# A change to a kernel

A Trainium2 kernel in Tile for eight cores. Each change is traced through the code before it is run; then its result is given, and at the end why.

## The inputs

From the reference program:

~~~python
kernel_name = 'mk_rec_standalone_d1_rec_9f20fc'
def setup_float32(seed: int = 0):
    np.random.seed(seed)
    _w = jnp.asarray
    def _rec_inputs():
        import jax
        import jax.numpy as jnp
        _rk = jax.random.key(0)
        r_sparse_embedding = -9.29491e-06 + 0.100016 * jax.random.normal(jax.random.fold_in(_rk, 1), (1024, 39, 64), jnp.float32)
        return r_sparse_embedding
    r_sparse_embedding = _rec_inputs()
    def _L0_rec_setup():
        import jax, jax.numpy as jnp
        import numpy as np
        B, F, E = (2048, 39, 64)
        HID = [64, 64, 64]
        def _cin_layer(Xk, X0, W, b):
            O = W.shape[0]
            Hk, Fdim = (Xk.shape[1], X0.shape[1])
            Wr = W.reshape(O, Hk, Fdim)
            return jnp.einsum('bhe,bfe,ohf->boe', Xk, X0, Wr) + b[None, :, None]
        key = jax.random.key(0)
        ks = jax.random.split(key, 10)
        x = jax.random.normal(ks[0], (B, F, E), dtype=jnp.float32) * 0.1
        in0, in12 = (F * F, F * HID[0])
        W0 = jax.random.normal(ks[1], (HID[0], in0), dtype=jnp.float32) * 0.02
        b0 = jnp.zeros((HID[0],), dtype=jnp.float32)
        W1 = jax.random.normal(ks[2], (HID[1], in12), dtype=jnp.float32) * 0.02
        b1 = jnp.zeros((HID[1],), dtype=jnp.float32)
        W2 = jax.random.normal(ks[3], (HID[2], in12), dtype=jnp.float32) * 0.02
        b2 = jnp.zeros((HID[2],), dtype=jnp.float32)
        fc_w = jax.random.normal(ks[4], (1, sum(HID)), dtype=jnp.float32) * 0.05
        fc_b = jnp.zeros((1,), dtype=jnp.float32)
        return {'sparse_embedding': x, 'W0': W0, 'b0': b0, 'W1': W1, 'b1': b1, 'W2': W2, 'b2': b2, 'fc_w': fc_w, 'fc_b': fc_b}
    _L0_rec_all = _L0_rec_setup()
    _L0_rec_in = {k: v for k, v in _L0_rec_all.items() if k in ('W0', 'b0', 'W1', 'b1', 'W2', 'b2', 'fc_w', 'fc_b', )}
    del _L0_rec_all
    return {
        "r_sparse_embedding": r_sparse_embedding,
        "L0_rec_W0": _L0_rec_in["W0"],
        "L0_rec_b0": _L0_rec_in["b0"],
        "L0_rec_W1": _L0_rec_in["W1"],
        "L0_rec_b1": _L0_rec_in["b1"],
        "L0_rec_W2": _L0_rec_in["W2"],
        "L0_rec_b2": _L0_rec_in["b2"],
        "L0_rec_fc_w": _L0_rec_in["fc_w"],
        "L0_rec_fc_b": _L0_rec_in["fc_b"],
    }
def setup_inputs():
    return {k: jnp.asarray(v).astype(jnp.bfloat16) for k, v in setup_float32(0).items()}
~~~

## The kernel

This version passes the check below.

~~~python
import concourse.bass as bass
from concourse import mybir
from concourse.masks import make_identity
BF = mybir.dt.bfloat16
F32 = mybir.dt.float32
MUL = mybir.AluOpType.mult
ADD = mybir.AluOpType.add
AF = mybir.ActivationFunctionType
AX = mybir.AxisListType
F, E, H = 39, 64, 64
NB = 128
N = NB * E
NC = 8
W = N // NC
HW = W // 2
SH = [(0, 0, 0), (22, 28, 34), (7, 16, 25), (3, 18, 33)]
PAIRS = [(0, 1), (0, 2), (0, 3), (1, 2), (1, 3), (2, 3)]
XR = 78
R3 = 3 * F
def input_shard_spec():
    return {"r_sparse_embedding": (("core_a", "core_b", "hbm"), None, None)}
def kernel(tc, ins, outs):
    nc = tc.nc
    x = ins["r_sparse_embedding"]
    W0, W1, W2 = ins["L0_rec_W0"], ins["L0_rec_W1"], ins["L0_rec_W2"]
    b0, b1, b2 = ins["L0_rec_b0"], ins["L0_rec_b1"], ins["L0_rec_b2"]
    fcw_d, fcb_d = ins["L0_rec_fc_w"], ins["L0_rec_fc_b"]
    out = outs[0]
    xv = x.rearrange("b f e -> f b e")
    xd = nc.dram_tensor("xd", [XR, N], BF)
    xdt = xd[:].tensor
    def xrows(first, step, stacks, c0, cols):
        return bass.AP(tensor=xdt, offset=first * N + c0, ap=[[step * N, stacks], [N, F], [1, cols]])
    with (
        tc.sbuf_pool(name="const", bufs=1) as cp,
        tc.sbuf_pool(name="res", bufs=1) as rp,
        tc.sbuf_pool(name="work", bufs=3) as wp,
        tc.psum_pool(name="ps", bufs=7) as pp,
        tc.psum_pool(name="pf", bufs=1) as pf,
    ):
        w0f = cp.tile([H, F * F], BF, name="w0f")
        nc.scalar.dma_start(out=w0f[:], in_=W0[:, :])
        w2f = cp.tile([H, H * F], BF, name="w2f")
        nc.scalar.dma_start(out=w2f[:], in_=W2[:, :])
        w1f = cp.tile([H, H * F], BF, name="w1f")
        nc.scalar.dma_start(out=w1f[:], in_=W1[:, :])
        fcw = cp.tile([H, 3], BF, name="fcw")
        nc.gpsimd.dma_start(out=fcw[:], in_=fcw_d[:, :].rearrange("a (l o) -> o (a l)", o=H), allow_slow_non_contiguous=True)
        bv = cp.tile([H, 3], BF, name="bv")
        for i, b in enumerate((b0, b1, b2)):
            nc.gpsimd.dma_start(out=bv[:, i : i + 1], in_=b[:].unsqueeze(1))
        fcb = cp.tile([1, 1], BF, name="fcb")
        nc.gpsimd.dma_start(out=fcb[:], in_=fcb_d[:].unsqueeze(1))
        ident = cp.tile([128, 128], BF, name="ident")
        make_identity(nc, ident[:])
        identf = cp.tile([128, 128], F32, name="identf")
        nc.vector.tensor_copy(identf[:], ident[:])
        sel = cp.tile([128, 2], BF, name="sel")
        nc.vector.memset(sel[:], 0.0)
        nc.vector.memset(sel[0:64, 0:1], 1.0)
        nc.vector.memset(sel[64:128, 1:2], 1.0)
        self_ = cp.tile([128, 2], F32, name="self_")
        nc.vector.tensor_copy(self_[:], sel[:])
        warm = cp.tile([1, 2], F32, name="warm")
        nc.scalar.activation(warm[0:1, 0:1], self_[0:1, 0:1], AF.Square)
        T, Y, V = [], [], []
        for c in range(NC):
            T.append(rp.tile([R3, 4, W], BF, name=f"T{c}"))
            Y.append(rp.tile([118, W], BF, name=f"Y{c}"))
            V.append(rp.tile([F, W], BF, name=f"V{c}"))
        for c in range(NC):
            nc.gpsimd.memset(Y[c][96:118, :], 1.0)
        nb = W // E
        for c in range(NC):
            c0 = c * W
            xc = xv[:, c * nb : (c + 1) * nb, :]
            t = T[c]
            if c == 0:
                nc.sync.dma_start(out=xd[0:F, c0 : c0 + W].rearrange("f (b e) -> f b e", e=E), in_=xc)
                nc.sync.dma_start(out=xd[F : 2 * F, c0 : c0 + W].rearrange("f (b e) -> f b e", e=E), in_=xc)
                nc.sync.dma_start(out=t[:, 0, :], in_=xrows(0, 0, 3, c0, W))
            else:
                nc.sync.dma_start(out=t[0:F, 0, :].rearrange("f (b e) -> f b e", e=E), in_=xc)
                src = t[0:F, 0, :]
                pitch = src.ap[0][0]
                nc.sync.dma_start(
                    out=bass.AP(tensor=xdt, offset=c0, ap=[[N, F], [F * N, 2], [1, W]]),
                    in_=bass.AP(tensor=src.tensor, offset=src.offset, ap=[[pitch, F], [0, 2], [1, W]]),
                )
                nc.sync.dma_start(out=t[F:R3, 0, :], in_=xrows(0, 0, 2, c0, W))
            for i in (1, 2, 3):
                s = SH[i]
                nc.sync.dma_start(out=t[:, i, :], in_=xrows(s[0], s[1] - s[0], 3, c0, W))
            nc.sync.dma_start(out=V[c][:], in_=xd[13 : 13 + F, c0 : c0 + W])
            nc.sync.dma_start(out=Y[c][39:64, :], in_=xd[0:25, c0 : c0 + W])
            nc.sync.dma_start(out=Y[c][103:117, :], in_=xd[25:39, c0 : c0 + W])
        xn = cp.tile([NB, F, E], BF, name="xn")
        nc.sync.dma_start(out=xn[:], in_=x[:, :, :])
        def pack(S, PW, L, lin, name):
            st = S[:].tensor
            pitch = S[:].ap[0][0]
            o0 = S[:].offset
            nc.vector.tensor_copy(S[:, 39:58, 0:39], S[:, 0:19, 0:39])
            D = cp.tile([H, 19, 77], BF, name="D" + name)
            nc.vector.tensor_tensor(
                D[:, :, 0:39],
                bass.AP(tensor=st, offset=o0 + 1, ap=[[pitch, H], [1, 19], [60, 39]]),
                bass.AP(tensor=st, offset=o0 + 59, ap=[[pitch, H], [59, 19], [60, 39]]),
                ADD,
            )
            nc.vector.tensor_copy(D[:, :, 39:77], D[:, :, 0:38])
            n = 0
            for t, (i, k) in enumerate(PAIRS):
                for j in range(3):
                    d = (SH[k][j] - SH[i][j]) % F
                    a = SH[i][j] % F
                    if d > 19:
                        d, a = F - d, SH[k][j] % F
                    dst, srcv = PW[:, t, F * j : F * j + F], D[:, d - 1, a : a + F]
                    if n % 3 == 0:
                        nc.scalar.copy(dst, srcv)
                    else:
                        nc.vector.tensor_copy(dst, srcv)
                    n += 1
            nc.vector.tensor_copy(PW[:, 6, 0:39], D[:, 12, 0:39])
            nc.vector.tensor_copy(
                PW[:, 6, 64:103], bass.AP(tensor=st, offset=o0, ap=[[pitch, H], [60, 39]])
            )
            if lin:
                nc.vector.tensor_copy(PW[:, 6, 39:64], S[:, 0:25, 58])
                nc.vector.tensor_copy(PW[:, 6, 103:117], S[:, 25:39, 58])
            ps = pp.tile([128, 7, H], BF, name="pw" + name, tag="a")
            for t in range(7):
                rows = 118 if t == 6 else R3
                nc.tensor.transpose(ps[0:rows, t, :], PW[:, t, 0:rows], ident[0:H, 0:H])
            nc.vector.tensor_copy(L[0:R3, 0:6, :], ps[0:R3, 0:6, :])
            nc.vector.tensor_copy(L[:, 6, :], ps[0:118, 6, :])
        PWq = cp.tile([H, 7, 128], BF, name="PWq")
        PWr = cp.tile([H, 7, 128], BF, name="PWr")
        nc.vector.memset(PWq[:], 0.0)
        nc.vector.memset(PWr[:], 0.0)
        Lq = cp.tile([118, 7, H], BF, name="Lq")
        Lr = cp.tile([118, 7, H], BF, name="Lr")
        Sq = cp.tile([H, 58, 59], BF, name="Sq")
        w0v = w0f[:].rearrange("o (f g) -> o f g", g=F)
        nc.vector.tensor_copy(Sq[:, 0:39, 0:39], w0v)
        nc.vector.tensor_copy(Sq[:, 0:39, 39:58], w0v[:, :, 0:19])
        nc.vector.tensor_copy(PWq[:, 6, 117:118], bv[:, 0:1])
        pack(Sq, PWq, Lq, False, "q")
        vt = pp.tile([F, H], F32, name="vt", tag="a")
        for h in range(H):
            nc.tensor.matmul(vt[:, h : h + 1], lhsT=w2f[:, F * h : F * h + F], rhs=fcw[:, 2:3], start=True, stop=True)
        vts = cp.tile([F, H], BF, name="vts")
        nc.vector.tensor_copy(vts[:], vt[:])
        vp = pp.tile([H, F], BF, name="vp", tag="a")
        nc.tensor.transpose(vp[:], vts[:], ident[0:F, 0:F])
        Vx = cp.tile([H, 59], BF, name="Vx")
        nc.vector.tensor_copy(Vx[:, 0:39], vp[:])
        nc.vector.tensor_copy(Vx[:, 39:58], vp[:, 0:19])
        nc.vector.tensor_copy(Vx[:, 58:59], fcw[:, 1:2])
        w1t = cp.tile([H, F, H], BF, name="w1t")
        w1v = w1f[:].rearrange("h (k f) -> h f k", f=F)
        nc.scalar.copy(w1t[:, 0:20, :], w1v[:, 0:20, :])
        nc.vector.tensor_copy(w1t[:, 20:39, :], w1v[:, 20:39, :])
        Sr = cp.tile([H, 58, 59], BF, name="Sr")
        for g in range(5):
            n = min(8, F - 8 * g)
            qp = pp.tile([H, 8, 59], F32, name=f"qp{g}", tag="a")
            for i in range(n):
                nc.tensor.matmul(qp[:, i, :], lhsT=w1t[:, 8 * g + i, :], rhs=Vx[:], start=True, stop=True)
            if g % 2:
                nc.scalar.copy(Sr[:, 8 * g : 8 * g + n, :], qp[:, 0:n, :])
            else:
                nc.vector.tensor_copy(Sr[:, 8 * g : 8 * g + n, :], qp[:, 0:n, :])
        nc.vector.tensor_copy(PWr[:, 6, 117:118], fcw[:, 0:1])
        pack(Sr, PWr, Lr, True, "r")
        b1r = cp.tile([H, 128], BF, name="b1r")
        nc.vector.tensor_copy(b1r[:], bv[:, 1:2].to_broadcast([H, 128]))
        cb = pp.tile([128, F], F32, name="cb", tag="a")
        nc.tensor.matmul(cb[:], lhsT=b1r[:], rhs=Vx[:, 0:39], start=True, stop=True)
        cbs = cp.tile([128, F], F32, name="cbs")
        nc.vector.tensor_copy(cbs[:], cb[:])
        kp = pp.tile([1, 1], F32, name="kp", tag="a")
        nc.tensor.matmul(kp[:], lhsT=bv[:, 1:2], rhs=fcw[:, 1:2], start=True, stop=False)
        nc.tensor.matmul(kp[:], lhsT=bv[:, 2:3], rhs=fcw[:, 2:3], start=False, stop=True)
        fcbf = cp.tile([1, 1], F32, name="fcbf")
        nc.vector.tensor_copy(fcbf[:], fcb[:])
        kst = cp.tile([1, 1], F32, name="kst")
        nc.vector.tensor_scalar(kst[:], kp[:], float(E), fcbf[0:1, 0:1], MUL, ADD)
        fin = pf.tile([128, 64], F32, name="fin")
        for c in range(NC):
            t = T[c]
            P = wp.tile([R3, 6, W], BF, name="P")
            for n, (i, k) in enumerate(PAIRS):
                nc.vector.tensor_tensor(P[:, n, :], t[:, i, :], t[:, k, :], MUL)
            nc.gpsimd.tensor_tensor(Y[c][0:F, :], t[0:F, 0, :], V[c][:], MUL)
            nc.scalar.activation(Y[c][64:103, :], t[0:F, 0, :], AF.Square)
            sb = []
            for nm, L in (("q", Lq), ("r", Lr)):
                ps = pp.tile([128, HW], F32, name="m" + nm, tag="a")
                for n in range(7):
                    for hf in range(2):
                        cs = slice(hf * HW, hf * HW + HW)
                        if n < 6:
                            lhsT, rhs = L[0:R3, n, :], P[:, n, cs]
                        else:
                            lhsT, rhs = L[:, 6, :], Y[c][:, cs]
                        nc.tensor.matmul(ps[64 * hf : 64 * hf + 64, :], lhsT=lhsT, rhs=rhs, start=n == 0, stop=n == 6)
                s = wp.tile([128, HW], BF, name="s" + nm)
                nc.scalar.copy(s[:], ps[:])
                sb.append(s)
            pr = wp.tile([128, HW], BF, name="pr")
            eng = nc.gpsimd if c < NC - 1 else nc.vector
            eng.tensor_tensor(pr[:], sb[0][:], sb[1][:], MUL)
            for k in range(HW // 128):
                nc.tensor.matmul(
                    fin[:, c * 8 + k : c * 8 + k + 5 : 4], lhsT=pr[:, 128 * k : 128 * k + 128], rhs=sel[:], start=True, stop=True
                )
        xs = cp.tile([NB, F], F32, name="xs")
        nc.vector.tensor_reduce(xs[:], xn[:], AX.X, ADD)
        nc.vector.tensor_tensor(xs[:], xs[:], cbs[:], MUL)
        yl = cp.tile([NB, 1], F32, name="yl")
        nc.vector.tensor_reduce(yl[:], xs[:], AX.X, ADD)
        fs = cp.tile([128, 64], F32, name="fs")
        nc.vector.tensor_copy(fs[:], fin[:])
        yp = pp.tile([1, NB], F32, name="yp", tag="a")
        nc.tensor.matmul(yp[:], lhsT=yl[:], rhs=identf[:], start=True, stop=False)
        nc.tensor.matmul(yp[:, 0:128:2], lhsT=self_[:, 0:1], rhs=fs[:], start=False, stop=False)
        nc.tensor.matmul(yp[:, 1:128:2], lhsT=self_[:, 1:2], rhs=fs[:], start=False, stop=True)
        mine = cp.tile([1, NB], BF, name="mine")
        nc.vector.tensor_scalar(mine[:], yp[:], kst[0:1, 0:1], None, ADD)
        every = cp.tile([1, 8, NB], BF, name="every")
        with tc.collective(replica_groups=[list(range(8))], shared_outs=[every[:]], sems=1) as cc:
            (recv,) = cc.sems
            cc.remote_dma_broadcast_einops(every[:], mine[:], remote_sem=recv, repeat="R p f -> S p R f")
            cc.wait_inc(recv, 16, acquire=[every[:]])
        nc.sync.dma_start(out=out[:, :].rearrange("(r b) o -> o r b", r=8), in_=every[:])
~~~

## The check

Each version is built for the chip and then run in the instruction-level simulator with its race detector on. The run must end, and the outputs must be finite and agree with the reference within bounds. A version can fail by a data race, a semaphore race, a deadlock, NaN or inf, wrong values, a read of memory that it has not written, or a refusal by the build. The simulator fills memory that was never written with NaN and refuses most reads of bytes that still belong to an earlier tile. Tile gives a tile its slot at its first write; tiles of one tag take their slots in the order in which the code first writes them, while other ready work may be reordered; a deadlock over slots is found when the kernel is built.

## Change 1, to the kernel above

~~~diff
--- before.py
+++ after.py
@@ -10,13 +10,27 @@
 F, E, H = 39, 64, 64
 NB = 128
 N = NB * E
-NC = 8
-W = N // NC
-HW = W // 2
+CH = [512, 512, 1024, 2048, 2048, 2048]
+C0 = [sum(CH[:i]) for i in range(len(CH))]
+SUB = [(c, o, min(1024, w)) for c, w in enumerate(CH) for o in range(0, w, 1024)]
+NS = len(SUB)
 SH = [(0, 0, 0), (22, 28, 34), (7, 16, 25), (3, 18, 33)]
-PAIRS = [(0, 1), (0, 2), (0, 3), (1, 2), (1, 3), (2, 3)]
+PAIRS = [(0, 1), (1, 2), (0, 2), (0, 3), (1, 3), (2, 3)]
+R3 = 3 * F
 XR = 78
-R3 = 3 * F
+def pack_runs(i, k):
+    pos = []
+    for j in range(3):
+        d, a = (SH[k][j] - SH[i][j]) % F, SH[i][j]
+        if d > 19:
+            d, a = F - d, SH[k][j]
+        pos.append((d, a))
+    (d0, a0), (d1, a1), (d2, a2) = pos
+    if d1 - d0 == d2 - d1 and a1 - a0 == a2 - a1:
+        return [(0, 3, d0, a0, d1 - d0, a1 - a0)]
+    if (d1 - d0) * 77 + a1 - a0 >= 0:
+        return [(0, 2, d0, a0, d1 - d0, a1 - a0), (2, 1, d2, a2, 0, 0)]
+    return [(0, 1, d0, a0, 0, 0), (1, 2, d1, a1, d2 - d1, a2 - a1)]
 def input_shard_spec():
     return {"r_sparse_embedding": (("core_a", "core_b", "hbm"), None, None)}
 def kernel(tc, ins, outs):
@@ -27,211 +41,302 @@
     fcw_d, fcb_d = ins["L0_rec_fc_w"], ins["L0_rec_fc_b"]
     out = outs[0]
     xv = x.rearrange("b f e -> f b e")
-    xd = nc.dram_tensor("xd", [XR, N], BF)
-    xdt = xd[:].tensor
-    def xrows(first, step, stacks, c0, cols):
-        return bass.AP(tensor=xdt, offset=first * N + c0, ap=[[step * N, stacks], [N, F], [1, cols]])
+    xds = [nc.dram_tensor(f"xd{c}", [XR, w], BF) for c, w in enumerate(CH)]
+    def xrows(c, dims, first):
+        w = CH[c]
+        return bass.AP(tensor=xds[c][:].tensor, offset=first * w, ap=[[s * w, n] for s, n in dims] + [[1, w]])
     with (
         tc.sbuf_pool(name="const", bufs=1) as cp,
         tc.sbuf_pool(name="res", bufs=1) as rp,
         tc.sbuf_pool(name="work", bufs=3) as wp,
         tc.psum_pool(name="ps", bufs=7) as pp,
         tc.psum_pool(name="pf", bufs=1) as pf,
+        tc.manual_schedule(),
     ):
-        w0f = cp.tile([H, F * F], BF, name="w0f")
-        nc.scalar.dma_start(out=w0f[:], in_=W0[:, :])
-        w2f = cp.tile([H, H * F], BF, name="w2f")
-        nc.scalar.dma_start(out=w2f[:], in_=W2[:, :])
-        w1f = cp.tile([H, H * F], BF, name="w1f")
-        nc.scalar.dma_start(out=w1f[:], in_=W1[:, :])
-        fcw = cp.tile([H, 3], BF, name="fcw")
-        nc.gpsimd.dma_start(out=fcw[:], in_=fcw_d[:, :].rearrange("a (l o) -> o (a l)", o=H), allow_slow_non_contiguous=True)
-        bv = cp.tile([H, 3], BF, name="bv")
-        for i, b in enumerate((b0, b1, b2)):
-            nc.gpsimd.dma_start(out=bv[:, i : i + 1], in_=b[:].unsqueeze(1))
-        fcb = cp.tile([1, 1], BF, name="fcb")
-        nc.gpsimd.dma_start(out=fcb[:], in_=fcb_d[:].unsqueeze(1))
-        ident = cp.tile([128, 128], BF, name="ident")
-        make_identity(nc, ident[:])
-        identf = cp.tile([128, 128], F32, name="identf")
-        nc.vector.tensor_copy(identf[:], ident[:])
-        sel = cp.tile([128, 2], BF, name="sel")
-        nc.vector.memset(sel[:], 0.0)
-        nc.vector.memset(sel[0:64, 0:1], 1.0)
-        nc.vector.memset(sel[64:128, 1:2], 1.0)
-        self_ = cp.tile([128, 2], F32, name="self_")
-        nc.vector.tensor_copy(self_[:], sel[:])
-        warm = cp.tile([1, 2], F32, name="warm")
-        nc.scalar.activation(warm[0:1, 0:1], self_[0:1, 0:1], AF.Square)
-        T, Y, V = [], [], []
-        for c in range(NC):
-            T.append(rp.tile([R3, 4, W], BF, name=f"T{c}"))
-            Y.append(rp.tile([118, W], BF, name=f"Y{c}"))
-            V.append(rp.tile([F, W], BF, name=f"V{c}"))
-        for c in range(NC):
-            nc.gpsimd.memset(Y[c][96:118, :], 1.0)
-        nb = W // E
-        for c in range(NC):
-            c0 = c * W
-            xc = xv[:, c * nb : (c + 1) * nb, :]
-            t = T[c]
-            if c == 0:
-                nc.sync.dma_start(out=xd[0:F, c0 : c0 + W].rearrange("f (b e) -> f b e", e=E), in_=xc)
-                nc.sync.dma_start(out=xd[F : 2 * F, c0 : c0 + W].rearrange("f (b e) -> f b e", e=E), in_=xc)
-                nc.sync.dma_start(out=t[:, 0, :], in_=xrows(0, 0, 3, c0, W))
+        V, G, A, SP = nc.vector, nc.gpsimd, nc.scalar, nc.sync
+        T = [rp.tile([128, 4, w], BF, name=f"T{c}") for c, w in enumerate(CH)]
+        Y = [rp.tile([103, 2, w], BF, name=f"Y{c}") for c, w in enumerate(CH)]
+        def x_xd(c):
+            for r in (0, F):
+                SP.dma_start(
+                    out=xds[c][r : r + F, :].rearrange("f (b e) -> f b e", e=E),
+                    in_=xv[:, C0[c] // E : (C0[c] + CH[c]) // E, :],
+                )
+        def x_T(c):
+            SP.dma_start(
+                out=T[c][0:F, 0, :].rearrange("f (b e) -> f b e", e=E),
+                in_=xv[:, C0[c] // E : (C0[c] + CH[c]) // E, :],
+            )
+        def T_xd(c):
+            src = T[c][0:F, 0, :]
+            w = CH[c]
+            SP.dma_start(
+                out=bass.AP(tensor=xds[c][:].tensor, offset=0, ap=[[w, F], [F * w, 2], [1, w]]),
+                in_=bass.AP(tensor=src.tensor, offset=src.offset, ap=[[src.ap[0][0], F], [0, 2], [1, w]]),
+            )
+        def xd_T(c, first):
+            if first:
+                SP.dma_start(out=T[c][0:R3, 0, :], in_=xrows(c, [(0, 3), (1, F)], 0))
             else:
-                nc.sync.dma_start(out=t[0:F, 0, :].rearrange("f (b e) -> f b e", e=E), in_=xc)
-                src = t[0:F, 0, :]
-                pitch = src.ap[0][0]
-                nc.sync.dma_start(
-                    out=bass.AP(tensor=xdt, offset=c0, ap=[[N, F], [F * N, 2], [1, W]]),
-                    in_=bass.AP(tensor=src.tensor, offset=src.offset, ap=[[pitch, F], [0, 2], [1, W]]),
-                )
-                nc.sync.dma_start(out=t[F:R3, 0, :], in_=xrows(0, 0, 2, c0, W))
+                SP.dma_start(out=T[c][F:R3, 0, :], in_=xrows(c, [(0, 2), (1, F)], 0))
             for i in (1, 2, 3):
                 s = SH[i]
-                nc.sync.dma_start(out=t[:, i, :], in_=xrows(s[0], s[1] - s[0], 3, c0, W))
-            nc.sync.dma_start(out=V[c][:], in_=xd[13 : 13 + F, c0 : c0 + W])
-            nc.sync.dma_start(out=Y[c][39:64, :], in_=xd[0:25, c0 : c0 + W])
-            nc.sync.dma_start(out=Y[c][103:117, :], in_=xd[25:39, c0 : c0 + W])
+                if i == 2:
+                    SP.dma_start(out=T[c][R3:128, 0:3, :], in_=xrows(c, [(1, 11), (13, 3)], 0))
+                SP.dma_start(out=T[c][0:R3, i, :], in_=xrows(c, [(s[1] - s[0], 3), (1, F)], s[0]))
+            SP.dma_start(out=Y[c][0:6, 0, :], in_=xrows(c, [(13, 3), (1, 2)], 11))
+            SP.dma_start(out=Y[c][0:6, 1, :], in_=xrows(c, [(13, 3), (1, 2)], 24))
+        w0f = cp.tile([H, F * F], BF, name="w0f")
+        w2f = cp.tile([H, H * F], BF, name="w2f")
+        w1f = cp.tile([H, H * F], BF, name="w1f")
+        fcw = cp.tile([H, 3], BF, name="fcw")
+        bv = cp.tile([H, 3], BF, name="bv")
+        fcb = cp.tile([1, 1], BF, name="fcb")
         xn = cp.tile([NB, F, E], BF, name="xn")
-        nc.sync.dma_start(out=xn[:], in_=x[:, :, :])
-        def pack(S, PW, L, lin, name):
-            st = S[:].tensor
-            pitch = S[:].ap[0][0]
-            o0 = S[:].offset
-            nc.vector.tensor_copy(S[:, 39:58, 0:39], S[:, 0:19, 0:39])
-            D = cp.tile([H, 19, 77], BF, name="D" + name)
-            nc.vector.tensor_tensor(
+        x_xd(0)
+        SP.dma_start(out=w0f[:], in_=W0[:, :])
+        SP.dma_start(out=w2f[:], in_=W2[:, :])
+        G.dma_start(out=fcw[:], in_=fcw_d[:, :].rearrange("a (l o) -> o (a l)", o=H), allow_slow_non_contiguous=True)
+        G.dma_start(out=bv[:, 0:1], in_=b0[:].unsqueeze(1))
+        x_T(1)
+        warm = cp.tile([1, 2], F32, name="warm")
+        V.memset(warm[:], 1.0)
+        A.activation(warm[0:1, 0:1], warm[0:1, 1:2], AF.Square)
+        ident = cp.tile([128, 128], BF, name="ident")
+        G.memset(T[0][96:128, 3, :], 1.0)
+        make_identity(nc, ident[:])
+        PWq = cp.tile([H, 7, 128], BF, name="PWq")
+        PWr = cp.tile([H, 7, 128], BF, name="PWr")
+        V.memset(PWq[:], 0.0)
+        V.memset(PWr[:, 6, :], 0.0)
+        sel = cp.tile([128, 2], BF, name="sel")
+        V.memset(sel[:], 0.0)
+        V.memset(sel[0:64, 0:1], 1.0)
+        V.memset(sel[64:128, 1:2], 1.0)
+        self_ = cp.tile([128, 2], F32, name="self_")
+        V.tensor_copy(self_[:], sel[:])
+        V.memset(Y[0][0:64, 0, :], 1.0)
+        G.memset(T[1][96:128, 3, :], 1.0)
+        G.memset(Y[1][0:64, 0, :], 1.0)
+        G.memset(T[2][96:128, 3, :], 1.0)
+        xd_T(0, True)
+        T_xd(1)
+        SP.dma_start(out=w1f[:], in_=W1[:, :])
+        x_T(2)
+        def make_D(S, D, eng):
+            st, pitch, o0 = S[:].tensor, S[:].ap[0][0], S[:].offset
+            eng.tensor_copy(S[:, 39:58, 0:39], S[:, 0:19, 0:39])
+            eng.tensor_tensor(
                 D[:, :, 0:39],
                 bass.AP(tensor=st, offset=o0 + 1, ap=[[pitch, H], [1, 19], [60, 39]]),
                 bass.AP(tensor=st, offset=o0 + 59, ap=[[pitch, H], [59, 19], [60, 39]]),
                 ADD,
             )
-            nc.vector.tensor_copy(D[:, :, 39:77], D[:, :, 0:38])
-            n = 0
+            eng.tensor_copy(D[:, :, 39:77], D[:, :, 0:38])
+        def pack(S, D, PW, lin, engs):
+            st, pitch, o0 = S[:].tensor, S[:].ap[0][0], S[:].offset
+            dt, dp, d0 = D[:].tensor, D[:].ap[0][0], D[:].offset
+            cps = []
             for t, (i, k) in enumerate(PAIRS):
-                for j in range(3):
-                    d = (SH[k][j] - SH[i][j]) % F
-                    a = SH[i][j] % F
-                    if d > 19:
-                        d, a = F - d, SH[k][j] % F
-                    dst, srcv = PW[:, t, F * j : F * j + F], D[:, d - 1, a : a + F]
-                    if n % 3 == 0:
-                        nc.scalar.copy(dst, srcv)
-                    else:
-                        nc.vector.tensor_copy(dst, srcv)
-                    n += 1
-            nc.vector.tensor_copy(PW[:, 6, 0:39], D[:, 12, 0:39])
-            nc.vector.tensor_copy(
-                PW[:, 6, 64:103], bass.AP(tensor=st, offset=o0, ap=[[pitch, H], [60, 39]])
+                for j, n, d, a, sd, sa in pack_runs(i, k):
+                    cps.append(
+                        (
+                            PW[:, t, F * j : F * (j + n)].rearrange("h (j f) -> h j f", f=F),
+                            bass.AP(
+                                tensor=dt, offset=d0 + (d - 1) * 77 + a, ap=[[dp, H], [sd * 77 + sa, n], [1, F]]
+                            ),
+                        )
+                    )
+            c13 = d0 + 12 * 77
+            cps.append((PW[:, 0:3, R3:128], bass.AP(tensor=dt, offset=c13, ap=[[dp, H], [13, 3], [1, 11]])))
+            cps.append(
+                (
+                    PW[:, 6, 32:38].rearrange("h (i f) -> h i f", f=2),
+                    bass.AP(tensor=dt, offset=c13 + 11, ap=[[dp, H], [13, 3], [1, 2]]),
+                )
             )
+            cps.append((PW[:, 6, 64:103], bass.AP(tensor=st, offset=o0, ap=[[pitch, H], [60, 39]])))
             if lin:
-                nc.vector.tensor_copy(PW[:, 6, 39:64], S[:, 0:25, 58])
-                nc.vector.tensor_copy(PW[:, 6, 103:117], S[:, 25:39, 58])
+                ln = o0 + 58
+                cps.append((PW[:, 3:6, R3:128], bass.AP(tensor=st, offset=ln, ap=[[pitch, H], [13 * 59, 3], [59, 11]])))
+                cps.append(
+                    (
+                        PW[:, 6, 0:6].rearrange("h (i f) -> h i f", f=2),
+                        bass.AP(tensor=st, offset=ln + 11 * 59, ap=[[pitch, H], [13 * 59, 3], [59, 2]]),
+                    )
+                )
+            for n, (o, i) in enumerate(cps):
+                e = engs[n % len(engs)]
+                (e.copy if e is A else e.tensor_copy)(o, i)
+        def transpose_w(PW, L, name, cpy):
             ps = pp.tile([128, 7, H], BF, name="pw" + name, tag="a")
             for t in range(7):
-                rows = 118 if t == 6 else R3
-                nc.tensor.transpose(ps[0:rows, t, :], PW[:, t, 0:rows], ident[0:H, 0:H])
-            nc.vector.tensor_copy(L[0:R3, 0:6, :], ps[0:R3, 0:6, :])
-            nc.vector.tensor_copy(L[:, 6, :], ps[0:118, 6, :])
-        PWq = cp.tile([H, 7, 128], BF, name="PWq")
-        PWr = cp.tile([H, 7, 128], BF, name="PWr")
-        nc.vector.memset(PWq[:], 0.0)
-        nc.vector.memset(PWr[:], 0.0)
-        Lq = cp.tile([118, 7, H], BF, name="Lq")
-        Lr = cp.tile([118, 7, H], BF, name="Lr")
+                nc.tensor.transpose(ps[:, t, :], PW[:, t, :], ident[0:H, 0:H])
+            cpy(L[:], ps[:])
+        Lq = cp.tile([128, 7, H], BF, name="Lq")
+        Lr = cp.tile([128, 7, H], BF, name="Lr")
+        Dq = cp.tile([H, 19, 77], BF, name="Dq")
+        Dr = cp.tile([H, 19, 77], BF, name="Dr")
         Sq = cp.tile([H, 58, 59], BF, name="Sq")
+        Sr = cp.tile([H, 58, 59], BF, name="Sr")
         w0v = w0f[:].rearrange("o (f g) -> o f g", g=F)
-        nc.vector.tensor_copy(Sq[:, 0:39, 0:39], w0v)
-        nc.vector.tensor_copy(Sq[:, 0:39, 39:58], w0v[:, :, 0:19])
-        nc.vector.tensor_copy(PWq[:, 6, 117:118], bv[:, 0:1])
-        pack(Sq, PWq, Lq, False, "q")
+        A.copy(Sq[:, 0:39, 39:58], w0v[:, :, 0:19])
+        V.tensor_copy(Sq[:, 0:39, 0:39], w0v)
+        V.tensor_copy(PWq[:, 6, 38:39], bv[:, 0:1])
+        make_D(Sq, Dq, V)
+        pack(Sq, Dq, PWq, False, [V, V, A])
         vt = pp.tile([F, H], F32, name="vt", tag="a")
         for h in range(H):
             nc.tensor.matmul(vt[:, h : h + 1], lhsT=w2f[:, F * h : F * h + F], rhs=fcw[:, 2:3], start=True, stop=True)
         vts = cp.tile([F, H], BF, name="vts")
-        nc.vector.tensor_copy(vts[:], vt[:])
+        transpose_w(PWq, Lq, "q", A.copy)
+        A.copy(vts[:], vt[:])
         vp = pp.tile([H, F], BF, name="vp", tag="a")
         nc.tensor.transpose(vp[:], vts[:], ident[0:F, 0:F])
         Vx = cp.tile([H, 59], BF, name="Vx")
-        nc.vector.tensor_copy(Vx[:, 0:39], vp[:])
-        nc.vector.tensor_copy(Vx[:, 39:58], vp[:, 0:19])
-        nc.vector.tensor_copy(Vx[:, 58:59], fcw[:, 1:2])
+        A.copy(Vx[:, 0:39], vp[:])
+        A.copy(Vx[:, 39:58], vp[:, 0:19])
+        G.tensor_copy(Vx[:, 58:59], fcw[:, 1:2])
         w1t = cp.tile([H, F, H], BF, name="w1t")
         w1v = w1f[:].rearrange("h (k f) -> h f k", f=F)
-        nc.scalar.copy(w1t[:, 0:20, :], w1v[:, 0:20, :])
-        nc.vector.tensor_copy(w1t[:, 20:39, :], w1v[:, 20:39, :])
-        Sr = cp.tile([H, 58, 59], BF, name="Sr")
+        P, ps, sb = {}, {}, {}
+        fin = pf.tile([128, 64], F32, name="fin")
+        def vec(s):
+            c, o, w = SUB[s]
+            t = T[c]
+            P[s] = wp.tile([128, 6, 1024], BF, name="P")
+            for n, (i, k) in enumerate(PAIRS):
+                V.tensor_tensor(P[s][:, n, 0:w], t[:, i, o : o + w], t[:, k, o : o + w], MUL)
+        def pairs(s):
+            c, o, w = SUB[s]
+            cs = slice(o, o + w)
+            G.tensor_tensor(Y[c][32:38, 0, cs], Y[c][0:6, 0, cs], Y[c][0:6, 1, cs], MUL)
+        def squares(s):
+            c, o, w = SUB[s]
+            A.activation(Y[c][64:103, 0, o : o + w], T[c][0:F, 0, o : o + w], AF.Square)
+        def mm(s, nm):
+            c, o, w = SUB[s]
+            hw = w // 2
+            L = Lq if nm == "q" else Lr
+            p = pp.tile([128, 512], F32, name="m" + nm, tag="a")
+            ps[nm, s] = p
+            for n in range(7):
+                for hf in range(2):
+                    if n < 6:
+                        lhsT, rhs = L[:, n, :], P[s][:, n, hf * hw : hf * hw + hw]
+                    else:
+                        lhsT, rhs = L[0:103, 6, :], Y[c][:, 0, o + hf * hw : o + hf * hw + hw]
+                    nc.tensor.matmul(p[64 * hf : 64 * hf + 64, 0:hw], lhsT=lhsT, rhs=rhs, start=n == 0, stop=n == 6)
+        def evac(s, nm):
+            hw = SUB[s][2] // 2
+            sb[nm, s] = wp.tile([128, 512], BF, name="s" + nm)
+            A.copy(sb[nm, s][:, 0:hw], ps[nm, s][:, 0:hw])
+        def prod(s, eng):
+            hw = SUB[s][2] // 2
+            sb["p", s] = wp.tile([128, 512], BF, name="pr")
+            eng.tensor_tensor(sb["p", s][:, 0:hw], sb["q", s][:, 0:hw], sb["r", s][:, 0:hw], MUL)
+        def finish(s):
+            c, o, w = SUB[s]
+            hw = w // 2
+            for k in range(hw // 128):
+                b = (C0[c] + o) // 128 + k
+                nc.tensor.matmul(
+                    fin[:, b : b + hw // 128 + 1 : hw // 128],
+                    lhsT=sb["p", s][:, 128 * k : 128 * k + 128], rhs=sel[:], start=True, stop=True,
+                )
+        squares(0)
+        vec(0)
+        pairs(0)
+        squares(1)
+        mm(0, "q")
+        evac(0, "q")
+        A.copy(w1t[:, 0:20, :], w1v[:, 0:20, :])
+        G.tensor_copy(w1t[:, 20:39, :], w1v[:, 20:39, :])
+        pairs(1)
+        vec(1)
+        xd_T(1, False)
+        T_xd(2)
+        x_T(3)
         for g in range(5):
             n = min(8, F - 8 * g)
             qp = pp.tile([H, 8, 59], F32, name=f"qp{g}", tag="a")
             for i in range(n):
                 nc.tensor.matmul(qp[:, i, :], lhsT=w1t[:, 8 * g + i, :], rhs=Vx[:], start=True, stop=True)
-            if g % 2:
-                nc.scalar.copy(Sr[:, 8 * g : 8 * g + n, :], qp[:, 0:n, :])
-            else:
-                nc.vector.tensor_copy(Sr[:, 8 * g : 8 * g + n, :], qp[:, 0:n, :])
-        nc.vector.tensor_copy(PWr[:, 6, 117:118], fcw[:, 0:1])
-        pack(Sr, PWr, Lr, True, "r")
+            A.copy(Sr[:, 8 * g : 8 * g + n, :], qp[:, 0:n, :])
+        G.tensor_copy(PWr[:, 6, 38:39], fcw[:, 0:1])
+        mm(1, "q")
+        evac(1, "q")
+        make_D(Sr, Dr, G)
+        G.memset(Y[2][0:64, 0, :], 1.0)
+        pack(Sr, Dr, PWr, True, [A])
+        transpose_w(PWr, Lr, "r", A.copy)
+        vec(2)
+        pairs(2)
+        squares(2)
+        xd_T(2, False)
+        T_xd(3)
+        x_T(4)
+        G.dma_start(out=bv[:, 1:2], in_=b1[:].unsqueeze(1))
+        G.dma_start(out=bv[:, 2:3], in_=b2[:].unsqueeze(1))
+        G.dma_start(out=fcb[:], in_=fcb_d[:].unsqueeze(1))
+        mm(0, "r")
+        evac(0, "r")
+        for c in (3, 4, 5):
+            for o in (0, 1024):
+                G.memset(T[c][96:128, 3, o : o + 1024], 1.0)
+                G.memset(Y[c][0:64, 0, o : o + 1024], 1.0)
+            xd_T(c, False)
+            if c < 5:
+                T_xd(c + 1)
+            if c < 4:
+                x_T(c + 2)
+        SP.dma_start(out=xn[:], in_=x[:, :, :])
+        for s in range(1, NS):
+            if s + 2 < NS:
+                pairs(s + 2)
+                squares(s + 2)
+            if s + 2 < NS:
+                vec(s + 2)
+            if s + 1 < NS:
+                mm(s + 1, "q")
+                evac(s + 1, "q")
+            prod(s - 1, G)
+            mm(s, "r")
+            evac(s, "r")
+            finish(s - 1)
+        prod(NS - 1, V)
+        identf = cp.tile([128, 128], F32, name="identf")
+        G.tensor_copy(identf[:], ident[:])
         b1r = cp.tile([H, 128], BF, name="b1r")
-        nc.vector.tensor_copy(b1r[:], bv[:, 1:2].to_broadcast([H, 128]))
+        G.tensor_copy(b1r[:], bv[:, 1:2].to_broadcast([H, 128]))
         cb = pp.tile([128, F], F32, name="cb", tag="a")
         nc.tensor.matmul(cb[:], lhsT=b1r[:], rhs=Vx[:, 0:39], start=True, stop=True)
         cbs = cp.tile([128, F], F32, name="cbs")
-        nc.vector.tensor_copy(cbs[:], cb[:])
+        A.copy(cbs[:], cb[:])
         kp = pp.tile([1, 1], F32, name="kp", tag="a")
         nc.tensor.matmul(kp[:], lhsT=bv[:, 1:2], rhs=fcw[:, 1:2], start=True, stop=False)
         nc.tensor.matmul(kp[:], lhsT=bv[:, 2:3], rhs=fcw[:, 2:3], start=False, stop=True)
         fcbf = cp.tile([1, 1], F32, name="fcbf")
-        nc.vector.tensor_copy(fcbf[:], fcb[:])
+        G.tensor_copy(fcbf[:], fcb[:])
         kst = cp.tile([1, 1], F32, name="kst")
-        nc.vector.tensor_scalar(kst[:], kp[:], float(E), fcbf[0:1, 0:1], MUL, ADD)
-        fin = pf.tile([128, 64], F32, name="fin")
-        for c in range(NC):
-            t = T[c]
-            P = wp.tile([R3, 6, W], BF, name="P")
-            for n, (i, k) in enumerate(PAIRS):
-                nc.vector.tensor_tensor(P[:, n, :], t[:, i, :], t[:, k, :], MUL)
-            nc.gpsimd.tensor_tensor(Y[c][0:F, :], t[0:F, 0, :], V[c][:], MUL)
-            nc.scalar.activation(Y[c][64:103, :], t[0:F, 0, :], AF.Square)
-            sb = []
-            for nm, L in (("q", Lq), ("r", Lr)):
-                ps = pp.tile([128, HW], F32, name="m" + nm, tag="a")
-                for n in range(7):
-                    for hf in range(2):
-                        cs = slice(hf * HW, hf * HW + HW)
-                        if n < 6:
-                            lhsT, rhs = L[0:R3, n, :], P[:, n, cs]
-                        else:
-                            lhsT, rhs = L[:, 6, :], Y[c][:, cs]
-                        nc.tensor.matmul(ps[64 * hf : 64 * hf + 64, :], lhsT=lhsT, rhs=rhs, start=n == 0, stop=n == 6)
-                s = wp.tile([128, HW], BF, name="s" + nm)
-                nc.scalar.copy(s[:], ps[:])
-                sb.append(s)
-            pr = wp.tile([128, HW], BF, name="pr")
-            eng = nc.gpsimd if c < NC - 1 else nc.vector
-            eng.tensor_tensor(pr[:], sb[0][:], sb[1][:], MUL)
-            for k in range(HW // 128):
-                nc.tensor.matmul(
-                    fin[:, c * 8 + k : c * 8 + k + 5 : 4], lhsT=pr[:, 128 * k : 128 * k + 128], rhs=sel[:], start=True, stop=True
-                )
+        V.tensor_scalar(kst[:], kp[:], float(E), fcbf[0:1, 0:1], MUL, ADD)
         xs = cp.tile([NB, F], F32, name="xs")
-        nc.vector.tensor_reduce(xs[:], xn[:], AX.X, ADD)
-        nc.vector.tensor_tensor(xs[:], xs[:], cbs[:], MUL)
+        V.tensor_reduce(xs[:], xn[:], AX.X, ADD)
+        V.tensor_tensor(xs[:], xs[:], cbs[:], MUL)
         yl = cp.tile([NB, 1], F32, name="yl")
-        nc.vector.tensor_reduce(yl[:], xs[:], AX.X, ADD)
+        V.tensor_reduce(yl[:], xs[:], AX.X, ADD)
+        finish(NS - 1)
         fs = cp.tile([128, 64], F32, name="fs")
-        nc.vector.tensor_copy(fs[:], fin[:])
+        V.tensor_copy(fs[:], fin[:])
         yp = pp.tile([1, NB], F32, name="yp", tag="a")
         nc.tensor.matmul(yp[:], lhsT=yl[:], rhs=identf[:], start=True, stop=False)
         nc.tensor.matmul(yp[:, 0:128:2], lhsT=self_[:, 0:1], rhs=fs[:], start=False, stop=False)
         nc.tensor.matmul(yp[:, 1:128:2], lhsT=self_[:, 1:2], rhs=fs[:], start=False, stop=True)
         mine = cp.tile([1, NB], BF, name="mine")
-        nc.vector.tensor_scalar(mine[:], yp[:], kst[0:1, 0:1], None, ADD)
+        V.tensor_scalar(mine[:], yp[:], kst[0:1, 0:1], None, ADD)
         every = cp.tile([1, 8, NB], BF, name="every")
         with tc.collective(replica_groups=[list(range(8))], shared_outs=[every[:]], sems=1) as cc:
             (recv,) = cc.sems
             cc.remote_dma_broadcast_einops(every[:], mine[:], remote_sem=recv, repeat="R p f -> S p R f")
             cc.wait_inc(recv, 16, acquire=[every[:]])
-        nc.sync.dma_start(out=out[:, :].rearrange("(r b) o -> o r b", r=8), in_=every[:])
+        SP.dma_start(out=out[:, :].rearrange("(r b) o -> o r b", r=8), in_=every[:])
~~~

### Trace

1. Hunks in the diff's order.
 - Constants: `CH` gives six chunks of 512, 512, 1024, 2048, 2048, 2048 columns (sum 8192). `SUB` gives nine sub-chunks: (0,0,512), (1,0,512), (2,0,1024), then two of 1024 for each of c=3,4,5. `PAIRS` is reordered and `pack_runs` is added.
 - DRAM: one `xd` becomes six `xds`.
 - `tc.manual_schedule()` joins the context list.
 - Tiles: `T[c]` grows to [128, 4, w], `Y[c]` becomes [103, 2, w], and `V` the tile list is gone, with `V` now naming the vector engine.
 - Loads: helpers `x_xd`, `x_T`, `T_xd`, `xd_T` on `nc.sync`.
 - Weights: `make_D`, `pack`, `transpose_w`. `PWr` is cleared only at index 6.
 - Main work: `vec`, `pairs`, `squares`, `mm`, `evac`, `prod`, `finish`, with calls interleaved by hand. Tag "a" keeps 7 buffers and work tags keep 3.
 - Tail: the same arithmetic, partly on other engines.

2. Row layout. Does the new 128-row product match the weights? `xrows(c, [(1, 11), (13, 3)], 0)` puts x rows p+13i into `T[c][R3:128, 0:3]`, for p=0..10. Pairs 0,1,2 are (0,1), (1,2), (0,2), so rows 117..127 hold x_p·x_{p+13}, x_{p+13}·x_{p+26} and x_p·x_{p+26}. The weight copy at `c13` uses steps 13 and 1, giving D[12] at p, 13+p, 26+p, and the last wraps to (26+p, p). These agree. Pairs 3,4,5 multiply slots 0,1,2 by slot 3, whose rows 117..127 are ones from `memset(T[c][96:128, 3, :], 1.0)`. That gives the linear terms, matching `PW[:, 3:6, R3:128]`.

3. The remainder. `Y[c][0:6, 0]` receives x rows 11,12,24,25,37,38, and `Y[c][0:6, 1]` receives 24,25,37,38,50,51, where 50 and 51 are copies of 11 and 12. Their product lands in rows 32:38, matching `PW[:, 6, 32:38]`. Row 38 is one and carries the bias at column 38. Rows 39..63 are ones against zero weights, and 64..102 are squares. `L[0:103, 6, :]` uses 103 rows. The layout is sound.

4. Is `PWr` fully written, with only index 6 cleared? Indices 0..5 get columns 0:117 from the runs; 0:3 get 117:128 from the copy at `c13`, and 3:6 get them because `lin` is true. Every column of 0..5 is written. For pair (0,1) `pack_runs` yields (17,22), (11,28), (5,34): one run with step −6·77+6, staying inside D.

5. Chunk 0 data. `x_xd(0)` writes both copies in `xds[0]`. The memsets of `T[0][96:128, 3, :]` and `Y[0][0:64, 0, :]` precede `xd_T(0, True)`, which fills slot 0 rows 0:117, slots 1..3, rows 117:128 and both Y blocks. `vec(0)` and `pairs(0)` stand after that call, so each of their reads has an earlier writer.

6. Chunk 1 data: who writes `T[1]` before its first full read? Before `vec(1)` the lines naming `T[1]` are `x_T(1)` (rows 0:39, slot 0), `G.memset(T[1][96:128, 3, :], 1.0)`, `T_xd(1)` (a read of rows 0:39, slot 0, into `xds[1]`) and `squares(1)` (a read of the same rows). The code then has
 `pairs(1)`
 `vec(1)`
 `xd_T(1, False)`.
 The only lines that fill slots 1 and 2, slot 0 rows 39:128, and slot 3 rows 0:96 are inside `xd_T(1, False)`, below the reader.

7. First trip of `vec(1)`: `SUB[1]` is (1, 0, 512), pair (0,1). It executes `V.tensor_tensor(P[s][:, n, 0:w], t[:, i, o : o + w], t[:, k, o : o + w], MUL)` on all 128 partitions of slots 0 and 1. Slot 1 has no writer at all at that point. Could the later DMA be ordered in front? Dependencies follow the traced order, so the later DMA write is a write-after-read against this instruction and must come after it. Under a manual schedule nothing printed moves the load ahead. `T[1]` is its own tile in a one-buffer pool and has its slot from its first write, so the unwritten bytes are not supplied by another path.

8. `pairs(1)` has the same fault. It reads `Y[1][0:6, 0, :]`, which holds the memset's ones, and `Y[1][0:6, 1, :]`, which has no writer before `xd_T(1, False)`. The memset covers plane 0 only.

9. Chunk 2 repeats it: `vec(2)`, `pairs(2)`, `squares(2)` stand above `xd_T(2, False)`. Only `x_T(2)` and the slot-3 memset precede. For c=3,4,5 the loop calls `xd_T(c, False)` before the `for s in range(1, NS)` loop, whose first `vec` is `vec(3)` on chunk 3; those reads are covered.

10. Slots: is there a cycle that would stop the build first? P has 3 buffers; `vec(3)` at s=1 needs `P[0]` free, and its last reader `mm(0, "r")` is traced earlier. At s=4, `vec(6)` needs `P[3]`, last read by `mm(3, "r")` at s=3. At s=6, `vec(8)` needs `P[5]`, read by `mm(5, "r")` at s=5. For `sq`, `evac(3, "q")` at s=2 needs `prod(0)`, done at s=1. Tag "a" allocations are each evacuated on the scalar queue soon after, in nearly the same order; `vt` and `pwq` swap their evacuations, but both are among the first seven. The sync queue waits only on memsets and copies traced earlier. No cycle follows.

11. Space: T is 65536 bytes per partition, Y 32768, P 36864, the other work tags 9216; constants are about 52 KB, giving roughly 196 KB against about 208 KiB usable. PSUM takes 7+1 banks. The operands check: G touches no PSUM, and partition starts are 0, 32, 64 and 96.

12. Weighing: the build has no printed reason to refuse, and chunk 0 is sound. The reads in `pairs(1)` and `vec(1)` of bytes never written occur on every schedule that respects traced order. NaN in `P[1]` would be the consequence, after the read itself. The forecast is a read of unwritten memory in chunk 1, with NaN as the alternative face of the same fault.

Verdict before the run: it reads memory that it has not written, or goes out of bounds (chance of passing: 4 in 100).

### Result

The version read memory that it had not written, or went out of bounds.

~~~text
concourse.bass_interp.WorkerFailure: Worker process crashed during simulation: 1 (exit code 1), 2 (exit code 1), 3 (exit code 1), 4 (exit code 1), 5 (exit code 1), 6 (exit code 1), 7 (exit code 1), 8 (exit code 1)
Worker 1 raised RuntimeError: Attempt to read data for sbuf tensor T1_112 (id: 7) accessed memory that's partially uninitialized
(The other workers' errors are in this exception's `raised`, and on stderr.)
~~~

## Trying a fix

Steps 6 and 7 found this fault: T1_112 in the message is `T[1]`, whose slot 0 rows 39:128 and slot 1 `vec(1)` reads above their only writer, `xd_T(1, False)`. Worker 1 supplies that line; all eight crashed. Steps 8 and 9 name the same slip in `pairs(1)` and chunk 2, also mended here.

~~~diff
--- before.py
+++ after.py
@@ -253,7 +253,7 @@
         A.copy(w1t[:, 0:20, :], w1v[:, 0:20, :])
         G.tensor_copy(w1t[:, 20:39, :], w1v[:, 20:39, :])
+        xd_T(1, False)
         pairs(1)
         vec(1)
-        xd_T(1, False)
         T_xd(2)
         x_T(3)
@@ -271,8 +271,8 @@
         pack(Sr, Dr, PWr, True, [A])
         transpose_w(PWr, Lr, "r", A.copy)
+        xd_T(2, False)
         vec(2)
         pairs(2)
         squares(2)
-        xd_T(2, False)
         T_xd(3)
         x_T(4)
~~~

Both loads now stand above their readers, while the order of the sync queue's transfers is unchanged. Each load still follows its `T_xd` and the memsets of `T` and `Y`, so ones cannot overwrite the loaded rows. No tile or byte is added, and no slot cycle appears. Chunks 3 to 5 already load first. The remaining risk is a second fault in the later pack, pipeline or tail that the first crash hid; it seems small. Chance of passing: 86 in 100.

The patched version passed the check.

The pass confirms that both moved loads make the multiplies of `vec(1)` and `vec(2)` depend on their data. It does not test either move alone, so the one for chunk 2 rests on the code, and the patched version was not run on a chip. The patch cures the fault. It gives up no part of the change except that the products of chunks 1 and 2 now wait for their loads.

## Why change 1 failed

A tile read takes the bytes of the writers traced above it. Tile tracks dependencies in traced order, so a load traced below a read is ordered behind the read instead of feeding it. That order comes from the code, not from the message. Before the change, one loop over `range(NC)` issued every chunk's loads above the loop that multiplied them. A chip would be harmed too (not run): it would multiply whatever bytes the SBUF held, and chunks 1 and 2 could contribute wrong sums.

The trace in hindsight. The forecast was right. Steps 6 and 7 decided it by listing the writers of `T[1]` above `vec(1)`. Step 10 is false where it says that the sync queue waits only on memsets and copies: by step 7, the loads in `xd_T(1, False)` wait for the reads of `vec(1)`. It is also false that each tag "a" tile is evacuated on the scalar queue, since `kp` and `yp` are read by `V.tensor_scalar`. Step 9 overlooks `G.memset(Y[2][0:64, 0, :], 1.0)`, which also precedes, and `squares(2)`, which it lists, reads only rows that `x_T(2)` wrote. None of this changes the forecast. Step 8's fault in `pairs(1)` and step 9's in `vec(2)` and `pairs(2)` are real in the code but not in the printed message; the patched version has neither. Its pass, with layout, slots and weights kept, bears out for the check the conclusions of steps 2 to 4, 10 and 11.

To carry over. When loads and compute are hand-interleaved through helper calls, list for each call, transfers included, every slot and row it reads, and confirm, chunk by chunk, that the writer whose data the read needs is traced above it.
